# A change to a kernel

A Trainium2 kernel in raw Bass. Each change is traced through the code before it is run; then its result is given, and at the end why.

## The inputs

From the reference program:

~~~python
kernel_name = 'mk_conv_preact_d2_conv_nchw8_r2_1a1ac5'
~~~

The reference program's inputs, by name, type and shape:

~~~text
x: float32 [2, 8, 256, 512]
L0_conv_Wq: float32 [8, 256, 256]
L0_conv_bq: float32 [8, 256]
L0_conv_q_conv_w: float32 [8, 8, 1, 7]
L0_conv_q_conv_b: float32 [8]
L0_conv_Wk: float32 [8, 256, 256]
L0_conv_bk: float32 [8, 256]
L0_conv_k_conv_w: float32 [8, 8, 1, 7]
L0_conv_k_conv_b: float32 [8]
L0_conv_Wv: float32 [8, 256, 256]
L0_conv_bv: float32 [8, 256]
L0_conv_v_conv_w: float32 [8, 8, 1, 7]
L0_conv_v_conv_b: float32 [8]
L0_conv_Wo: float32 [8, 256, 256]
L0_conv_bo: float32 [8, 256]
L0_conv_o_conv_w: float32 [8, 8, 1, 1]
L0_conv_o_conv_b: float32 [8]
L1_conv_weight: float32 [8, 8, 3, 3]
L1_conv_bias: float32 [8]
~~~

## The kernel

This version passes the check below. Parts that the changes do not touch are left out, as marked.

~~~python
import math
from contextlib import ExitStack
import numpy as np
import concourse.bass as bass
from concourse import mybir
FP32 = mybir.dt.float32
BF16 = mybir.dt.bfloat16
ALU = mybir.AluOpType
ACT = mybir.ActivationFunctionType
AX = mybir.AxisListType
B, C, F, W = 2, 8, 256, 512
P = 128
# ... lines 13 to 47 left out
def sphere_plan():
# ... lines 49 to 57 left out
    uses = {h0: [(h - h0, r, s, k) for h in range(h0, h0 + n) for (r, s), k in taps[h].items()] for h0, n in spans}
    shifts = {h0: sorted({s for _, _, s, _ in uses[h0]}) for h0, _ in spans}
    for h0, n in spans:
        if len(shifts[h0]) <= KR:
            r0 = min(min(r for _, r, _, _ in uses[h0]), F - KR)
            assert max(r for _, r, _, _ in uses[h0]) < r0 + KR
            windows.append((h0, n, r0, shifts[h0], len(entries)))
            for s in shifts[h0]:
                add_entry([(r - r0, h, k) for h, r, sh, k in uses[h0] if sh == s])
    for h0, n in spans:
        if len(shifts[h0]) > KR:
            slots = []
            for r in sorted({r for _, r, _, _ in uses[h0]}):
                for s in sorted({sh for _, row, sh, _ in uses[h0] if row == r}):
# ... lines 72 to 77 left out
            for t in range(len(tiles)):
                for d in range(2):
                    add_entry([(place[r, s][2], h, k) for h, r, s, k in uses[h0] if place[r, s][:2] == (t, d)])
# ... lines 81 to 141 left out
def primed(engine, sems, n):
    for s in sems:
        engine.sem_inc(s, n)
def project(nc, T, Y):
    with ExitStack() as ctx:
# ... lines 147 to 186 left out
        acc_full = [sem(f"p_acc_full{s}") for s in range(2)]
# ... lines 188 to 192 left out
        def _(sp):
            primed(sp, y_out, 1)
# ... lines 195 to 215 left out
        def _(act):
# ... lines 217 to 226 left out
            def high_part(i, cc):
                act.wait_ge(w_in[cc], 16 * (i + 1))
                act.wait_ge(acc_full[cc], 1 + i * B * WT)
# ... lines 230 to 241 left out
        def _(pool):
            nc.gpsimd.memset(ones[:], 1.0 / P).then_inc(ones_set, 1)
            nc.gpsimd.memset(zero[:], 0.0).then_inc(zero_set, 1)
            with pool.Fori(0, C // 2) as i:
                for cc in range(2):
                    pool.wait_ge(wh_done, 2 * i + cc + 1)
                    nc.gpsimd.tensor_tensor(wl[cc][:], w[cc][:], wh[cc][:], ALU.subtract).then_inc(w_split, 1)
        @block.vector
        def _(v):
            primed(v, y_ready, 1)
            for k, (b, g) in enumerate(ORDER):
                t0 = (b * C + g * CPG) * FH
                v.wait_ge(x_in[k], 16)
                for t in range(GT):
                    nc.vector.bn_stats(stats[:, b * GROUPS + g, 6 * t:6 * t + 6], x[:, t0 + t, :]).then_inc(tile_stats, 1)
            v.wait_ge(tile_stats, B * GROUPS * GT)
            for k in range(B * GROUPS):
                nc.vector.bn_aggr(mv[:, k, :], stats[:, k, :]).then_inc(group_stats, 1)
            v.wait_ge(stat_sums, 1)
            nc.vector.tensor_copy(mean[:], acc[WT - 1][:, 0, 0:B * GROUPS]).then_inc(dve, 1)
            nc.vector.tensor_tensor(dev[:], mv[:, :, 0], acc[WT - 1][:, 0, 0:B * GROUPS], ALU.subtract).then_inc(group_stats, 1)
            v.wait_ge(group_stats, B * GROUPS + 1)
            nc.vector.tensor_tensor(dev2[:], dev[:], dev[:], ALU.mult).then_inc(group_stats, 1)
            v.wait_ge(stat_sums, 2)
            nc.vector.tensor_copy(var[:], acc[WT - 1][:, 0, B * GROUPS:2 * B * GROUPS]).then_inc(dve, 1)
            v.wait_ge(dve, 2)
            nc.vector.tensor_scalar(vare[:], var[:], 1e-5, None, ALU.add).then_inc(dve, 1)
            v.wait_ge(std_ready, 1)
            nc.vector.reciprocal(rstd[:], std[:]).then_inc(dve, 1)
            v.wait_ge(dve, 4)
            nc.vector.scalar_tensor_tensor(shift[:], mean[:], -1.0, rstd[:], ALU.mult, ALU.mult).then_inc(dve, 1)
            v.wait_ge(dve, 5)
            for k, (b, g) in enumerate(ORDER):
                t0, kg = (b * C + g * CPG) * FH, b * GROUPS + g
                nc.vector.tensor_scalar(x[:, t0:t0 + GT, :], x[:, t0:t0 + GT, :], rstd[:, kg:kg + 1], shift[:, kg:kg + 1],
                                        ALU.mult, ALU.add).then_inc(normed, 1)
            for k, (b, g) in enumerate(ORDER):
                t0 = (b * C + g * CPG) * FH
                v.wait_ge(x_hi, k + 1)
                nc.vector.tensor_tensor(xl[:, t0:t0 + GT, :], x[:, t0:t0 + GT, :], xh[:, t0:t0 + GT, :], ALU.subtract).then_inc(x_lo, 1)
            with v.Fori(0, C // 2) as i:
                for cc in range(2):
                    v.wait_ge(bias_in[cc], 16 * (i + 1))
                    for b in range(B):
                        for t in range(WT):
                            n = (i * 2 + cc) * B + b
                            v.wait_ge(acc_full[cc], 1 + (i * B + b) * WT + t + 1)
                            v.wait_ge(y_out[t], 1 + 16 * n)
                            nc.vector.tensor_tensor(y[t][:], acc[t][:, :, 0:QKV // 2], bias[cc][:], ALU.add).then_inc(y_ready[t], 1)
        @block.tensor
        def _(pe):
            primed(pe, acc_full, 1)
            pe.wait_ge(ones_set, 1)
            pe.wait_ge(group_stats, B * GROUPS)
            nc.tensor.matmul(acc[WT - 1][:, 0, 0:B * GROUPS], ones[:], mv[:, :, 0], start=True, stop=True)
            nc.tensor.matmul(acc[WT - 1][:, 0, B * GROUPS:2 * B * GROUPS], ones[:], mv[:, :, 1], start=True, stop=False).then_inc(stat_sums, 1)
            pe.wait_ge(group_stats, B * GROUPS + 2)
            nc.tensor.matmul(acc[WT - 1][:, 0, B * GROUPS:2 * B * GROUPS], ones[:], dev2[:], start=False, stop=True).then_inc(stat_sums, 1)
            with pe.Fori(0, C // 2) as i:
                for cc in range(2):
                    pe.wait_ge(w_split, 2 * i + cc + 1)
                    for b in range(B):
                        pe.wait_ge(x_lo, i * 2 + b + 1)
                        for t in range(WT):
                            n = (i * 2 + cc) * B + b
                            pe.wait_ge(y_ready[t], 1 + n)
                            for half in range(2):
                                cols = slice(half * (QKV // 2), (half + 1) * (QKV // 2))
                                for fh in range(FH):
                                    tile = bass.ds(i * (2 * FH) + (b * C + cc) * FH + fh, 1)
                                    hi = xh[:, tile, t * P:(t + 1) * P].rearrange("p a n -> p (a n)")
                                    lo = xl[:, tile, t * P:(t + 1) * P].rearrange("p a n -> p (a n)")
                                    out = acc[t][:, half, 0:QKV // 2]
                                    nc.tensor.matmul(out, hi, wh[cc][:, fh, cols], start=fh == 0, stop=False)
                                    nc.tensor.matmul(out, hi, wl[cc][:, fh, cols], start=False, stop=False)
                                    last = nc.tensor.matmul(out, lo, wh[cc][:, fh, cols], start=False, stop=fh == FH - 1)
                            last.then_inc(acc_full[cc], 1)
def convolve(nc, T, Y, QK, V):
    with ExitStack() as ctx:
        sb, ps, sem = allocators(nc, ctx)
# ... lines 322 to 327 stand in the diff
        CW = 2 * RW * OW
        OI = C // 4
        LEAD = 2
        gate = sb("c_gate", [1, 2])
        band = sb("c_band", [P, 3, C * OW])
        qk = sb("c_qk", [P, 2, C, KF, CW])
        qk_bias = sb("c_qk_bias", [P, KF, C])
        v_bias = sb("c_v_bias", [C * OW, 1])
        cos = sb("c_cos", [P, 2, KF * CW])
        sin = sb("c_sin", [P, 2, KF * CW])
        win = [sb(f"c_win{s}", [P, QKV]) for s in range(LOADED)]
        vout = [sb(f"c_v{s}", [C * OW, F]) for s in range(SLOTS)]
        straight = [sb(f"c_straight{s}", [P, OI, KF, CW]) for s in range(2)]
        turned = [sb(f"c_turned{s}", [P, OI, KF, CW]) for s in range(2)]
        hi = [sb(f"c_hi{s}", [P, OI, KF, CW], BF16) for s in range(2)]
        lo = [sb(f"c_lo{s}", [P, OI, KF, CW], BF16) for s in range(2)]
        acc_qk = [ps(f"c_acc_qk{s}", [P, 512]) for s in range(SLOTS)]
        acc_v = [ps(f"c_acc_v{s}", [P, 512]) for s in range(SLOTS)]
        consts_in = sem("c_consts_in")
        win_in = [sem(f"c_win_in{s}") for s in range(LOADED)]
        acc_full = sem("c_acc_full")
        qk_read = sem("c_qk_read")
        v_read = sem("c_v_read")
        v_stored = [sem(f"c_v_stored{s}") for s in range(SLOTS)]
        item_taken = sem("c_item_taken")
        gated = sem("c_gated")
        turn_done = sem("c_turn_done")
        sin_done = sem("c_sin_done")
        cos_done = sem("c_cos_done")
        rope_done = sem("c_rope_done")
        hi_done = sem("c_hi_done")
        lo_done = sem("c_lo_done")
        hi_stored = [sem(f"c_hi_stored{s}") for s in range(2)]
        lo_stored = [sem(f"c_lo_stored{s}") for s in range(2)]
        NCONST = KW + 2 * FH + 1 + 2
# ... lines 363 to 369 stand in the diff
            return 2 * (r - LEAD) + x
        def flat(tile):
# ... lines 372 to 378 stand in the diff
            for kf in range(KF):
                sp.dma_start(qk_bias[:, kf, :],
                             T["qkv_conv_b"][kf // FH:kf // FH + 1].broadcast_to([P, C])).then_inc(consts_in, 16)
            sp.dma_start(v_bias[:],
                         T["qkv_conv_b"][2].rearrange("(o w a) -> o w a", w=1, a=1).broadcast_to([C, OW, 1])).then_inc(consts_in, 16)
# ... lines 384 to 390 stand in the diff
                    s = j % LOADED
                    sp.wait_ge(acc_full, freed(b * BR + i, j, LOADED))
                    sp.dma_start(win[s][:], Y[b, bass.ds((i * RW + j) * OW, KW)].rearrange("w c f -> (w c) f")).then_inc(win_in[s], 16)
# ... lines 394 to 402 stand in the diff
                    load_and_store(b, i)
# ... lines 404 to 413 stand in the diff
                    s = j % SLOTS
                    w = win[j % LOADED]
                    pe.wait_ge(win_in[j % LOADED], 16 * (uses(r, j, LOADED) + 1))
                    pe.wait_ge(qk_read, freed(r, j))
                    pe.wait_ge(v_read, freed(r, j))
                    for kf in range(KF):
                        nc.tensor.matmul(acc_qk[s][:, kf * C * OW:(kf + 1) * C * OW], w[:, kf * P:(kf + 1) * P],
                                         band[:, kf // FH, :], start=True, stop=True)
                    nc.tensor.matmul(acc_v[s][0:C * OW, 0:F], band[:, 2, :], w[:, 2 * F:3 * F],
# ... lines 423 to 442 stand in the diff
                v.wait_ge(sin_done, item(r, x) + 1)
                v.wait_ge(cos_done, item(r, x) + 1)
# ... lines 445 to 451 stand in the diff
                if not first:
                    add(r - 1, 1)
                if convolving:
                    if not first:
                        v.wait_ge(item_taken, item(r, 0))
                    windows(r, range(0, 4))
                if not first:
                    low(r - 1, 1)
                if convolving:
                    windows(r, range(4, 8))
                turn(r, 1)
                add(r, 0)
                if convolving:
                    windows(r, range(8, 11))
                low(r, 0)
                if convolving:
                    windows(r, range(11, RW))
            with v.Fori(0, LEAD) as r:
                windows(r, range(RW))
            full_round(LEAD, first=True)
            with v.Fori(LEAD + 1, ROUNDS) as r:
                full_round(r)
            with v.Fori(ROUNDS, ROUNDS + LEAD) as r:
                full_round(r, convolving=False)
            add(ROUNDS + LEAD - 1, 1)
            low(ROUNDS + LEAD - 1, 1)
        @block.gpsimd
        def _(pool):
            for first in range(LEAD, ROUNDS + LEAD, 2):
                tables = [t[:, (first - LEAD) // 2 % 2:(first - LEAD) // 2 % 2 + 1].broadcast_to([P, OI, KF * CW]) for t in (cos, sin)]
                with pool.Fori(first, first + 2) as r:
                    for x in range(2):
                        pool.wait_ge(turn_done, item(r, x) + 1)
                        nc.gpsimd.tensor_tensor(flat(straight[x]), flat(straight[x]), tables[0], ALU.mult).then_inc(cos_done, 1)
# ... lines 486 to 502 stand in the diff
            def store(r, x, part, parts, stored):
                b, half, o = ((r - LEAD) >> 2) & 1, ((r - LEAD) >> 1) & 1, (r & 1) * (2 * OI) + x * OI
                for m in range(OI):
# ... lines 506 to 518 stand in the diff
                    high(r - 1, 1)
                if convolving:
                    windows(r, range(0, 4))
                take(r, 1, done)
                if not first:
                    store_low(r - 1, 1)
                if convolving:
                    windows(r, range(4, 8))
                high(r, 0)
                if convolving:
                    windows(r, range(8, RW))
                store_low(r, 0)
            with act.Fori(0, LEAD) as r:
                windows(r, range(RW))
            take(LEAD, 0, LEAD * RW)
            full_round(LEAD, LEAD * RW, first=True)
            take(LEAD + 1, 0, (LEAD + 1) * RW)
            with act.Fori(LEAD + 1, ROUNDS) as r:
                full_round(r, r * RW)
                take(r + 1, 0, r * RW + RW)
            with act.Fori(ROUNDS, ROUNDS + LEAD - 1) as r:
                full_round(r, ROUNDS * RW, convolving=False)
                take(r + 1, 0, ROUNDS * RW)
            full_round(ROUNDS + LEAD - 1, ROUNDS * RW, convolving=False)
# ... lines 543 to 550 stand in the diff
        QT = W // P
        STEPS = HEADS * QT
        CHANNELS = 2
        UNITS = B * CHANNELS
        ITERATIONS = C // CHANNELS
        DV = DH + 1
        KROWS = 3 * DH
        SHIFTED = KROWS + 2
        PROBS = 2
        PARTS = 4
        ident = sb("a_ident", [P, P])
        ident16 = sb("a_ident16", [P, P], BF16)
        o = [sb(f"a_o{s}", [P, QT, F]) for s in range(2)]
        q = [sb(f"a_q{u}", [SHIFTED, HEADS, W], BF16) for u in range(UNITS)]
        k = [sb(f"a_k{u}", [SHIFTED, HEADS, W], BF16) for u in range(UNITS)]
        v = [sb(f"a_v{s}", [P, QT, F]) for s in range(2)]
        vp = [sb(f"a_vp{s}", [P, QT * HEADS, DV + DH], BF16) for s in range(2)]
        wo = [sb(f"a_wo{s}", [P, FH, F]) for s in range(CHANNELS)]
        bo = [sb(f"a_bo{s}", [P, FH]) for s in range(CHANNELS)]
        negmax = [sb(f"a_negmax{u}", [P, STEPS]) for u in range(UNITS)]
        maxparts = [sb(f"a_maxparts{u}", [P, 2 * HEADS, QT], BF16) for u in range(UNITS)]
        maxrows = [sb(f"a_maxrows{u}", [2 * HEADS, W], BF16) for u in range(UNITS)]
        prob = [sb(f"a_prob{s}", [P, QT, W]) for s in range(PROBS)]
        ph = [sb(f"a_ph{s}", [P, QT, W], BF16) for s in range(PARTS)]
        pl = [sb(f"a_pl{s}", [P, QT, W], BF16) for s in range(PARTS)]
        inverse = [sb(f"a_inverse{s}", [P, QT]) for s in range(2)]
        oT = sb("a_oT", [P, FH, W])
        z = [sb(f"a_z{s}", [P, W]) for s in range(FH)]
        row = [ps(f"a_row{s}", [P, W]) for s in range(2)]
        col = [ps(f"a_col{s}", [P, W]) for s in range(2)]
        mix = [ps(f"a_mix{s}", [P, QT, DV]) for s in range(2)]
        turned = ps("a_turned", [2 * HEADS, W])
        out = ps("a_out", [P, W])
        const_in = sem("a_const_in")
        ident16_set = sem("a_ident16_set")
        ones_set = sem("a_ones_set")
        qk_in = [sem(f"a_qk_in{u}") for u in range(UNITS)]
        max_in = [sem(f"a_max_in{u}") for u in range(UNITS)]
        v_in = [sem(f"a_v_in{s}") for s in range(2)]
        wo_in = [sem(f"a_wo_in{s}") for s in range(CHANNELS)]
        v_hi = sem("a_v_hi")
        v_lo = sem("a_v_lo")
        row_full = sem("a_row_full")
        max_done = sem("a_max_done")
        max_hi = sem("a_max_hi")
        max_split = sem("a_max_split")
        max_turned = sem("a_max_turned")
        max_kept = sem("a_max_kept")
        col_full = sem("a_col_full")
        exp_done = sem("a_exp_done")
        hi_act = sem("a_hi_act")
        hi_dve = sem("a_hi_dve")
        lo_dve = sem("a_lo_dve")
        lo_pool = sem("a_lo_pool")
        mixed = sem("a_mixed")
        inverted = sem("a_inverted")
        normed = sem("a_normed")
        out_full = sem("a_out_full")
        out_kept = sem("a_out_kept")
        z_stored = [sem(f"a_z_stored{s}") for s in range(FH)]
        QK_LOADS = 6
        HI_ACT, LO_DVE, LO_POOL = 3, 1, 3
        SPLIT = STEPS
        EXP = STEPS + 7
        MIX = EXP + 2 * QT + 1
        NORM = MIX + QT
        TAIL = NORM + (HEADS - 1) * QT + 3
        BODY = UNITS * STEPS
        assert TAIL + 2 * 2 * FH + 2 < BODY
        def pipeline(engine, ops):
            at = [[f for p, f in ops if p == t] for t in range(2 * BODY)]
            for t in range(BODY):
                for f in at[t]:
                    f(0)
            with engine.Fori(0, ITERATIONS - 1) as i:
                for t in range(BODY):
                    for f in at[BODY + t]:
                        f(i)
                    for f in at[t]:
                        f(i + 1)
# ... lines 631 to 835 left out
def residual(nc, T, Z, X1, S, mat_h, mat_l):
    with ExitStack() as ctx:
        sb, ps, sem = allocators(nc, ctx)
        NB = F // KR
        U = 4
        TURNS = NB // 2 // U
        START = 2 * U
# ... lines 843 to 868 left out
        acc_full = sem("r_acc_full")
# ... lines 870 to 898 left out
        def _(sp):
# ... lines 900 to 904 left out
            for b, i, s, n in pairs(sp):
                rows = bass.ds((i * U + s) * 2 * KR, 2 * KR)
                sp.wait_ge(acc_full, START + 2 * (n - U) + 2)
                sp.dma_start(z[s][:], Z[b, rows].rearrange("(t h) c w -> (h c) t w", t=2)).then_inc(z_in[s], 16)
                sp.wait_ge(x1_ready, START + 2 * (n - U) + 2)
# ... lines 910 to 915 left out
        def _(pe):
            primed(pe, [acc_full], START)
            pe.wait_ge(consts_in, 16 * NCONST)
            pe.wait_ge(l_ready, 2 * C)
            def make(e, o, chunk, k):
                pe.wait_ge(mat_lo, START + k - 1)
# ... lines 922 to 926 left out
            for b, i, s, n in pairs(pe):
                pe.wait_ge(z_in[s], 16 * (b * TURNS + i + 1))
                pe.wait_ge(x1_ready, START + 2 * (n - 2) + 2)
                for t in range(2):
                    nc.tensor.matmul(acc[s % 2 * 2 + t][:], wmix[:], z[s][:, t, :], start=True, stop=True).then_inc(acc_full, 1)
# ... lines 932 to 938 left out
        def _(v):
            primed(v, [x1_ready, mat_lo], START)
# ... lines 941 to 951 left out
            for b, i, s, n in pairs(v):
                v.wait_ge(x_in[s], 32 * (b * TURNS + i + 1))
                v.wait_ge(x1_stored[s], START + 16 * (b * TURNS + i))
                for t in range(2):
                    v.wait_ge(acc_full, START + 2 * n + t + 1)
                    nc.vector.scalar_tensor_tensor(x1[s][:, t, NEAR:NEAR + W], acc[s % 2 * 2 + t][:], bmix[:], x[s][:, t, :],
                                                   ALU.add, ALU.add).then_inc(x1_ready, 1)
                for t in range(2):
                    v.wait_ge(x1_ready, START + 2 * n + t + 1)
# ... lines 961 to 978 left out
        def _(act):
            primed(act, x1_stored, START)
# ... lines 981 to 991 left out
            for b, i, s, n in pairs(act):
                act.wait_ge(x1_ready, START + 2 * n + 2)
# ... lines 994 to 1004 left out
            for s in range(U):
                act.wait_ge(x1_stored[s], START + 16 * B * TURNS)
def sphere(nc, T, X1, XP, S, mat_h, mat_l, out):
    with ExitStack() as ctx:
# ... lines 1009 to 1028 left out
        acc_full = [sem(f"s_acc_full{s}") for s in range(B)]
# ... lines 1030 to 1042 left out
        def polar_blocks():
            before = 0
            for m, (h0, n, tiles, e0) in enumerate(SPHERE_POLAR):
                yield len(SPHERE_WINDOWS) + m, h0, n, len(tiles), before, e0
                before += len(tiles)
# ... lines 1048 to 1065 left out
        def _(sp):
# ... lines 1067 to 1082 left out
            for at, h0, n, tiles, before, e0 in polar_blocks():
# ... lines 1084 to 1095 left out
        def _(act):
            act.wait_ge(consts_in, 16 * NCONST)
            def normalise(step, b, source, cols):
# ... lines 1099 to 1102 left out
                act.wait_ge(acc_full[b], step)
# ... lines 1104 to 1116 left out
            for at, h0, n, tiles, before, e0 in polar_blocks():
                for t in range(before, before + tiles):
                    for b in range(B):
                        normalise(NW + t, b, polar[:, t, b, :], W + 1)
                        if t == before:
# ... lines 1122 to 1128 left out
        def _(v):
# ... lines 1130 to 1133 left out
            def finish(at, steps, b, n):
                v.wait_ge(acc_full[b], steps)
# ... lines 1136 to 1144 left out
            for at, h0, n, tiles, before, e0 in polar_blocks():
                for t in range(before, before + tiles):
                    for b in range(B):
                        low(NW + t, b, W + 1)
                for b in range(B):
                    finish(at, NW + before + tiles, b, n)
        @block.tensor
        def _(pe):
# ... lines 1153 to 1158 left out
            for at, h0, n, r0, shifts, e0 in windows(pe):
                for b in range(B):
# ... lines 1161 to 1164 left out
                    last.then_inc(acc_full[b], 1)
            for at, h0, n, tiles, before, e0 in polar_blocks():
                for t in range(tiles):
                    for b in range(B):
                        pe.wait_ge(xl_done[b], NW + before + t + 1)
# ... lines 1170 to 1173 left out
                        last.then_inc(acc_full[b], 1)
# ... lines 1175 to 1183 left out
    S = dram("S", (P, B, 2))
# ... lines 1185 to 1222 left out
~~~

## The check

Each version is built for the chip and then run in the instruction-level simulator with its race detector on. The run must end, and the outputs must be finite and agree with the reference within bounds. A version can fail by a data race, a semaphore race, a deadlock, NaN or inf, wrong values, a read of memory that it has not written, or a refusal by the build. The simulator fills memory that was never written with NaN and refuses most reads of bytes that still belong to an earlier tile. The race detector takes semaphore waits and drains, with what follows from them, as order. Queue order serves between TensorE's matmuls and transposes, except in the row-tile case below; on another engine it does not order a compute instruction's write after an earlier compute instruction's read, whatever the distance. It also counts as data races, when nothing orders them, two engines on one PSUM bank and 32-partition quadrant, reads included; two matmuls from different row tiles of one tiling mode into one bank and quadrant; and two Pool instructions in which different Q7 cores both read or both write the same 16 partitions, the cores being counted from each operand's start partition. A wait on an engine's compute instruction covers its earlier compute instructions. Most reads of SBUF or PSUM bytes last written under another tensor's name are refused, padding included.

## Change 1, to the kernel above

~~~diff
--- before.py
+++ after.py
@@ -322,6 +322,7 @@
         KF = 2 * FH
         SLOTS = 4
         LOADED = 8
+        START = LOADED
         RW = WINDOWS // 4
         BR = WINDOWS // RW
         ROUNDS = B * BR
@@ -363,7 +364,7 @@
         block = ctx.enter_context(nc.Block())
         def freed(r, j, slots=SLOTS):
             before = j - slots if j >= slots else (RW - 1 - j) // slots * slots + j - RW
-            return SLOTS + r * RW + max(before, -SLOTS) + 1
+            return START + r * RW + before + 1
         def uses(r, j, slots=SLOTS):
             return r * len(range(j % slots, RW, slots)) + j // slots
         def item(r, x):
@@ -372,7 +373,7 @@
             return tile[:].rearrange("p o k w -> p o (k w)")
         @block.sync
         def _(sp):
-            primed(sp, v_stored, SLOTS)
+            primed(sp, v_stored, START)
             for w in range(KW):
                 sp.dma_start(band[w * C:(w + 1) * C].rearrange("c k (o w) -> c (k o) w", w=OW),
                              T["taps"][:, :, KW - 1 - w:KW - 1 - w + OW]).then_inc(consts_in, 16)
@@ -384,7 +385,7 @@
             sp.dma_start(cos[:], T["cos"]).then_inc(consts_in, 16)
             sp.dma_start(sin[:], T["sin"]).then_inc(consts_in, 16)
             def store_v(b, i, j):
-                sp.wait_ge(v_read, SLOTS + (b * BR + i) * RW + j + 1)
+                sp.wait_ge(v_read, START + (b * BR + i) * RW + j + 1)
                 sp.dma_start(V[b, :, bass.ds((i * RW + j) * OW, OW), :], vout[j % SLOTS][:]).then_inc(v_stored[j % SLOTS], 16)
             def load_and_store(b, i):
                 for j in range(RW):
@@ -394,9 +395,9 @@
                     if j >= SLOTS:
                         store_v(b, i, j - SLOTS)
                     elif used(i):
-                        store_v(b, i - 1, RW - SLOTS + j)
+                        store_v(b, i - 1, RW - START + j)
                     elif b:
-                        store_v(b - 1, BR - 1, RW - SLOTS + j)
+                        store_v(b - 1, BR - 1, RW - START + j)
             for b in range(B):
                 load_and_store(b, 0)
                 with sp.Fori(1, BR) as i:
@@ -404,10 +405,10 @@
             for j in range(RW - SLOTS, RW):
                 store_v(B - 1, BR - 1, j)
             for s in range(SLOTS):
-                sp.wait_ge(v_stored[s], SLOTS + 16 * uses(ROUNDS, s))
+                sp.wait_ge(v_stored[s], START + 16 * uses(ROUNDS, s))
         @block.tensor
         def _(pe):
-            primed(pe, [acc_full], SLOTS)
+            primed(pe, [acc_full], START)
             pe.wait_ge(consts_in, 16 * NCONST)
             with pe.Fori(0, ROUNDS) as r:
                 for j in range(RW):
@@ -423,20 +424,20 @@
                                      start=True, stop=True).then_inc(acc_full, 1)
         @block.vector
         def _(v):
-            primed(v, [qk_read, rope_done, lo_done], SLOTS)
+            primed(v, [qk_read, rope_done, lo_done], START)
             nc.vector.memset(gate[:], 0.0).then_inc(gated, 1)
             v.wait_ge(gated, 1)
             v.wait_ge(consts_in, 16 * NCONST)
             def windows(r, js):
                 for j in js:
-                    v.wait_ge(acc_full, SLOTS + r * RW + j + 1)
+                    v.wait_ge(acc_full, START + r * RW + j + 1)
                     nc.vector.tensor_tensor(
                         qk[:, bass.ds((r >> 1) & 1, 1), :, :, bass.ds((r & 1) * (RW * OW) + j * OW, OW)].rearrange("p a o k w -> p k (a o) w"),
                         acc_qk[j % SLOTS][:, 0:KF * C * OW].rearrange("p (k o w) -> p k o w", k=KF, w=OW),
                         qk_bias[:].unsqueeze(3).broadcast_to([P, KF, C, OW]), ALU.add).then_inc(qk_read, 1)
             def turn(r, x):
                 v.wait_ge(item_taken, item(r, x) + 1)
-                v.wait_ge(rope_done, SLOTS + item(r, x) - 1)
+                v.wait_ge(rope_done, START + item(r, x) - 1)
                 nc.vector.tensor_copy(gate[:, 1:2], gate[:, 0:1]).then_inc(gated, 1)
                 nc.vector.stream_shuffle(flat(turned[x]), flat(straight[x]), [d ^ 1 for d in range(32)]).then_inc(turn_done, 1)
             def add(r, x):
@@ -445,7 +446,7 @@
                 nc.vector.tensor_tensor(flat(straight[x]), flat(straight[x]), flat(turned[x]), ALU.add).then_inc(rope_done, 1)
             def low(r, x):
                 v.wait_ge(hi_done, item(r, x) + 1)
-                v.wait_ge(lo_stored[x], SLOTS + 16 * OI * (r - LEAD))
+                v.wait_ge(lo_stored[x], START + 16 * OI * (r - LEAD))
                 nc.vector.tensor_tensor(flat(lo[x]), flat(straight[x]), flat(hi[x]), ALU.subtract).then_inc(lo_done, 1)
             def full_round(r, first=False, convolving=True):
                 turn(r, 0)
@@ -486,17 +487,17 @@
                         nc.gpsimd.tensor_tensor(flat(turned[x]), flat(turned[x]), tables[1], ALU.mult).then_inc(sin_done, 1)
         @block.scalar
         def _(act):
-            primed(act, [v_read] + hi_stored + lo_stored, SLOTS)
+            primed(act, [v_read] + hi_stored + lo_stored, START)
             act.wait_ge(consts_in, 16 * NCONST)
             def windows(r, js):
                 for j in js:
                     s = j % SLOTS
-                    act.wait_ge(acc_full, SLOTS + r * RW + j + 1)
-                    act.wait_ge(v_stored[s], SLOTS + 16 * uses(r, j))
+                    act.wait_ge(acc_full, START + r * RW + j + 1)
+                    act.wait_ge(v_stored[s], START + 16 * uses(r, j))
                     nc.scalar.activation(vout[s][:], acc_v[s][0:C * OW, 0:F], ACT.Identity, bias=v_bias[:]).then_inc(v_read, 1)
             def take(r, x, done):
-                act.wait_ge(qk_read, SLOTS + done)
-                act.wait_ge(lo_done, SLOTS + item(r, x) - 1)
+                act.wait_ge(qk_read, START + done)
+                act.wait_ge(lo_done, START + item(r, x) - 1)
                 nc.scalar.activation(straight[x][:].rearrange("p o k w -> p (o k w)"),
                                      qk[:, bass.ds(((r - LEAD) >> 1) & 1, 1), bass.ds((r & 1) * (2 * OI) + x * OI, OI)].rearrange("p a o k w -> p (a o k w)"),
                                      ACT.Copy).then_inc(item_taken, 1)
@@ -506,13 +507,13 @@
                     act.dma_start(QK[bass.ds(b, 1), bass.ds(o + m, 1), part, :, :, bass.ds(half * CW, CW)].rearrange("a o k (f p) w -> p (a o k f) w", p=P),
                                   parts[x][:, m]).then_inc(stored[x], 16)
             def high(r, x):
-                act.wait_ge(rope_done, SLOTS + item(r, x) + 1)
-                act.wait_ge(hi_stored[x], SLOTS + 16 * OI * (r - LEAD))
+                act.wait_ge(rope_done, START + item(r, x) + 1)
+                act.wait_ge(hi_stored[x], START + 16 * OI * (r - LEAD))
                 nc.scalar.activation(flat(hi[x]), flat(straight[x]), ACT.Copy).then_inc(hi_done, 1)
                 act.wait_ge(hi_done, item(r, x) + 1)
                 store(r, x, 0, hi, hi_stored)
             def store_low(r, x):
-                act.wait_ge(lo_done, SLOTS + item(r, x) + 1)
+                act.wait_ge(lo_done, START + item(r, x) + 1)
                 store(r, x, 1, lo, lo_stored)
             def full_round(r, done, first=False, convolving=True):
                 if not first:
@@ -543,8 +544,8 @@
             high(ROUNDS + LEAD - 1, 1)
             store_low(ROUNDS + LEAD - 1, 1)
             for s in range(2):
-                act.wait_ge(hi_stored[s], SLOTS + 16 * OI * ROUNDS)
-                act.wait_ge(lo_stored[s], SLOTS + 16 * OI * ROUNDS)
+                act.wait_ge(hi_stored[s], START + 16 * OI * ROUNDS)
+                act.wait_ge(lo_stored[s], START + 16 * OI * ROUNDS)
 def attend(nc, T, QK, V, Z):
     with ExitStack() as ctx:
         sb, ps, sem = allocators(nc, ctx)
~~~

### Trace

1. The diff, hunk by hunk.
 - h1: new constant `START = LOADED`, 8.
 - h2: `freed` loses `max(before, -SLOTS)` and starts from START. It sets waits on acc_full (win slots), qk_read and v_read (PSUM slots).
 - h3: v_stored primed with START.
 - h4: the v_read wait in `store_v` starts from START.
 - h5: the carried-over stores name window `RW - START + j` instead of `RW - SLOTS + j`; buffers vout and DRAM V.
 - h6: final v_stored waits from START; acc_full primed with START.
 - h7, h8: qk_read, rope_done, lo_done primed with START; Vector waits on acc_full, rope_done, lo_stored shifted.
 - h9, h10, h11: v_read, hi_stored, lo_stored primed with START; ScalarE waits shifted, the final ones included.

2. RW. `WINDOWS` and `OW` are set in lines left out of the printed kernel. The printed slices constrain them: `bass.ds(half * CW, CW)` with half 0 or 1 covers W = 512, so CW = 256 = 2·RW·OW and RW·OW = 128. `acc_qk` of 512 words holds KF·C·OW = 32·OW, so OW ≤ 16. The `windows` calls split at 4, 8 and 11, so RW > 11. RW = 16 with OW = 8 fits and is used below. RW = 32 with OW = 4 would leave the arithmetic of the last windows alike.

3. Are the primes and waits consistent after the shift? Each semaphore primed with 4 is now primed with 8: acc_full, qk_read, rope_done, lo_done, v_read, v_stored, hi_stored, lo_stored. Waits on acc_full: `START + r * RW + j + 1` on Vector and ScalarE, and `freed` on SP. On rope_done: `START + item - 1` and `START + item + 1`. On lo_done: the same pair. On v_stored: `START + 16 * uses(r, j)`. item_taken, hi_done, turn_done, sin_done and cos_done are unprimed, and their waits carry no base. For the first item (0), `turn` needs rope_done ≥ 7 and has 8; item 2 needs 9, which is the first `add`. Before the change these were 3 of 4 and 5. Every base moved by 4 on both sides, so the bases close.

4. `freed` with slots = 4 on TensorE. r = 0, j = 0: before = 15 // 4 * 4 + 0 - 16 = -4, target 8 - 4 + 1 = 5, primed 8. j = 3: before = 12 // 4 * 4 + 3 - 16 = -1, target 8, primed. j = 4: before = 0, target 9, one real read. r = 1, j = 0: target 8 + 16 - 4 + 1 = 21, thirteen reads, which is window 12, the last user of bank slot 0. Last round, j = 15: before = 11, window 11 read. No PSUM slot is refilled early.

5. `freed` with slots = 8 on SP. r = 0, j = 0: before = 15 // 8 * 8 - 16 = -8, target 1. j = 7: before = 8 + 7 - 16 = -1, target 8, primed. r = 1, j = 0: target 8 + 16 - 8 + 1 = 17, nine windows multiplied, which is window 8, the last user of win[0]. Formerly the max made j = 0 to 3 wait for window 12; that was stricter than win needs. Is dropping it safe for win? win[0] is last read by TensorE for window 8, and the increment sits on the last matmul of that window, `.then_inc(acc_full, 1)`. The load is therefore ordered after those reads. The trn2 TensorE page in the Trainium skill says matmuls complete in program order, so the count also covers the earlier matmuls. Closed for win. The looser wait does let SP reach the store below sooner.

6. The stores. Round 0, SP: at j = 4 to 15, `store_v(b, i, j - SLOTS)` stores windows 0 to 11. In round 1, j = 0 to 3 takes `store_v(b, i - 1, RW - START + j)`, windows 8, 9, 10 and 11 of round 0. Were those not already stored? They were, at j = 12 to 15 of round 0. Windows 12 to 15 of round 0 appear in no call: j - SLOTS reaches 11 at most, and the closing loop `range(RW - SLOTS, RW)` covers only the last round of the last batch. The same holds for the `elif b` branch, with 8 to 11 of round BR - 1.

7. Do the v_stored counts still add up? Slot 0 receives stores at j = 4, 8, 12 and the next round's j = 0, four per round as before. `uses(ROUNDS, 0)` is 4·ROUNDS and is reached. The second store of window 8 uses slot 8 % 4 = 0, where window 12 would have used 12 % 4 = 0. So no count runs short and no hang arises.

8. Is the repeated store ordered with ScalarE's write of window 12 into vout[0]? ScalarE for r = 0, j = 12 waits `acc_full >= 8 + 13` and `v_stored[0] >= 8 + 16 * 3 = 56`, that is, three stores: windows 0, 4, 8. It then writes `vout[s][:]` with s = 0. SP for the fourth slot-0 store waits acc_full ≥ 17 (step 5) and `v_read >= START + 0 + 8 + 1 = 17`, window 8. Its strongest earlier wait is the store of window 11, v_read ≥ 20. Window 12's activation gives 21. So SP never waits for window 12 before reading vout[0].

9. Could ScalarE's wait order the write after the read instead? Its 56 counts only three full stores; the fourth store would bring 72, which is awaited at r = 1, j = 0. Could TensorE's acc_full order it? ScalarE needs acc_full 21, and TensorE window 12 waits for win_in[4], qk_read and v_read of window 8. The win load for window 12 is issued before SP's repeated store, so no edge comes from that store either. The DMA read of vout[0] and ScalarE's write of window 12 have no order in either direction. The same pair occurs on slots 1 and 2 with windows 13 and 14, and at every round boundary. In the passing version the fourth store waited for v_read of window 12, which closed exactly this gap.

10. A second effect on the semaphore: the third and fourth stores of vout[0] can now both be in flight on v_stored[0] while ScalarE waits for 56. The DMA page of the Trainium skill warns that early engine completions of a second DMA can fill the count of the first. This is a semaphore fault from the same line. The fourth store's increments come after its data access, so the data pair is met no later in natural order.

11. Beyond the race, V columns of windows 12 to 15 in all rounds but the last are never written, and `attend` takes V as an argument. That would be unwritten DRAM or NaN later, far after round 1 of the convolution.

12. Weighing. The bases and `freed` are sound. The line `store_v(b, i - 1, RW - START + j)` makes SP read a vout slot that ScalarE is filling, with no wait between, at the first round boundary. That is independent of the schedule for a detector based on order. The shared v_stored count is the nearest rival, then the unwritten V. Forecast: a data race on vout.

Verdict before the run: it fails with a data race (chance of passing: 2 in 100).

### Result

The version failed with a data race.

~~~text
RaceCondition: Single-core race (core 0)
READ(c_v1) without proper synchronization with prior op WRITE(c_v1) which is Activation instruction #43, but this READ is only synchronized with Activation instructions through #42. The current op is SDMA packets on HWDGE queue of SP (qSPDynamicHW) engines 0,1,2,3,4,5,6,7 (#124 on engine 0).
Prior Instruction I-2619 : ACT Activation wait:S[c_v_stored1]>=R[Activation_tmp_2616] out=[dt.float32@c_v1_set:[[256, 80], [1, 256]]] in=[dt.float32@c_acc_v1_set:[[512, 80], [1, 256]], dt.float32@c_v_bias_set:[[1, 80], [1, 1]], 1, 0] func=ActivationFunctionType.Identity  update:S[c_v_read]++1
Current Instruction I-1154 :  SP DMACopy out=[dt.float32@V_set:R[SP_tmp_1152][[133120, 8], [256, 10], [1, 256]], R64[SP_bcreg1_lo:SP_bcreg1_hi]] in=[dt.float32@c_v1_set:[[256, 80], [1, 1], [1, 256]], R64[SP_bcreg1_lo:SP_bcreg1_hi]] queue=qSPDynamicHW mode=Copy oob_is_err=True cce_op=AluOpType.bypass single_packet=False ant_dge_precooked=False  update:S[c_v_stored1]+=16
~~~

## Trying a fix

Steps 6, 8 and 9 found it: I-1154 reads `c_v1`, covered through Activation #42, not #43. With 80 rows OW is 10, so RW is likely 13: the boundary read is window 5, the write window 9. Both carried-over calls must name `RW - SLOTS + j`.

~~~diff
--- before.py
+++ after.py
@@ -396,7 +396,7 @@
                         store_v(b, i, j - SLOTS)
                     elif used(i):
-                        store_v(b, i - 1, RW - START + j)
+                        store_v(b, i - 1, RW - SLOTS + j)
                     elif b:
-                        store_v(b - 1, BR - 1, RW - START + j)
+                        store_v(b - 1, BR - 1, RW - SLOTS + j)
             for b in range(B):
                 load_and_store(b, 0)
~~~

Each carried-over store again waits on `v_read` for the window it reads, and every window is stored once, so `v_stored` counts match buffer uses. START remains the common prime. The remaining risk is `freed` without its clamp: with RW = 13 and eight slots its offsets run from -8 to -1 and name the last user of each win slot, so targets in round 0 stay within the prime of 8. A pass is expected. Chance of passing: 95 in 100.

The patched version passed the check.

The pass confirms that the two calls were the fault and that `START` elsewhere can stay; the patched version was not run on a chip. The patch cures it and gives up only the change's h5. The forecast's "targets in round 0 stay within the prime of 8" holds for j = 0 to 7 alone: j = 8 to 12 need 9 to 13. RW = 13 was inferred, since `WINDOWS` stands in left-out lines; the V stride in the message, 133120 = 520 * 256, fits it, as 520 = 4 * 13 * 10.

## Why change 1 failed

By the check, a read must be synchronized with the prior write of its bytes. Before the change, `RW - SLOTS + j` named the window just written to the slot, so the `v_read` wait inside `store_v` covered that write. START is a semaphore base, while SLOTS is the store lag.

A chip would be harmed: windows 9 to 12 of every round but the last are never stored, and window 9's data can land in window 5's columns (not run).

The trace in hindsight. The forecast of a data race on vout was right. Steps 6, 8 and 9 decided it, their window numbers apart: `RW - START + j` repeats stores and skips the last four windows, and no wait orders a repeated store against ScalarE's next write to its slot.

False numbers follow from step 2's guess "CW = 256" on left-out lines; it is 260, and RW·OW is 130, not 128, with RW 13 and OW 10, not "RW = 16 with OW = 8".
- Step 4: "target 5" for j = 0 is 8; the target for j = 3 is 7, not 8; "j = 15" does not exist, and the last window, j = 12, has before = 8. The 21 for r = 1, j = 0 is right, but as 8 + 13 - 1 + 1.
- Step 5: "target 1" is 4; the target for j = 7 is 3, not 8; the 17 is right, as 8 + 13 - 5 + 1. The old max altered j = 0, 5, 6, 7, not "j = 0 to 3", and made them wait for window 9, not 12.
- Step 6: round 0 stores windows 0 to 8 at j = 4 to 12, not 0 to 11 at j = 4 to 15; the repeated windows are 5 to 8, not 8 to 11 (in the `elif b` branch too), first stored at j = 9 to 12; j - SLOTS reaches 8, not 11; "Windows 12 to 15" are 9 to 12.
- Step 7: slot 0's fourth store comes at the next round's j = 3, not j = 0; its four per round is right (the other slots get three).
- Step 8: "store of window 11, v_read ≥ 20" is window 8, 17; the fourth slot-0 store, at j = 3, follows acc_full ≥ 20, not 17, which still does not cover window 12.
- Step 9: "windows 13 and 14" are 9 and 10.
- Step 11: "windows 12 to 15" are again 9 to 12.

Step 10's shared count and step 11's unwritten V, neither reported, are absent from the patched version.

To carry over. When one constant is replaced by another across semaphore bases, check each use that is an index or a pipeline lag rather than a base, and list which windows are stored across a round boundary.
